# A change to a kernel

A Trainium2 kernel in Tile for eight cores. Each change is traced through the code before it is run; then its result is given, and at the end why.

## The inputs

From the reference program:

~~~python
kernel_name = 'mk_conv_preact_d2_conv_nchw512_6dc32e'
_drawn_inputs = setup_float32
def setup_float32(seed: int = 0):
    np.random.seed(seed)
    _w = jnp.asarray
    def _rec_inputs():
        import jax
        import jax.numpy as jnp
        _gk = jax.random.key(0)
        x = -9.26e-05 + 0.9999 * jax.random.normal(jax.random.fold_in(_gk, 1), (32, 512, 48, 48), jnp.float32)
        return x
    x = _rec_inputs()
    def _L0_conv_setup():
        import jax, jax.numpy as jnp
        import numpy as np
        K = 3
        M = 4
        key = jax.random.key(0)
        ks = jax.random.split(key, 10)
        N, C, H, W = (32, 512, 48, 48)
        Cm = C // M
        P = 512
        sc = 0.05
        x = jax.random.normal(ks[0], (N, C, H, W), jnp.float32)
        Wc = jax.random.normal(ks[1], (Cm, C), jnp.float32) * sc
        bc = jax.random.normal(ks[2], (Cm,), jnp.float32) * sc
        Wkk = jax.random.normal(ks[3], (K * K,), jnp.float32) * sc
        bkk = jax.random.normal(ks[4], (K * K,), jnp.float32) * sc
        Wck = jax.random.normal(ks[5], (Cm, 2), jnp.float32) * sc
        bck = jax.random.normal(ks[6], (Cm,), jnp.float32) * sc
        b_ad = jax.random.normal(ks[7], (Cm,), jnp.float32) * sc
        Wf = jax.random.normal(ks[8], (P, Cm), jnp.float32) * sc
        bf = jax.random.normal(ks[9], (P,), jnp.float32) * sc
        return {'x': x, 'Wc': Wc, 'bc': bc, 'Wkk': Wkk, 'bkk': bkk, 'Wck': Wck, 'bck': bck, 'b_ad': b_ad, 'Wf': Wf, 'bf': bf}
    _L0_conv_all = _L0_conv_setup()
    _L0_conv_in = {k: v for k, v in _L0_conv_all.items() if k in ('Wc', 'bc', 'Wkk', 'bkk', 'Wck', 'bck', 'b_ad', 'Wf', 'bf', )}
    del _L0_conv_all
    def _L1_conv_setup():
        import jax, jax.numpy as jnp
        import numpy as np
        key = jax.random.key(0)
        k1, k2 = jax.random.split(key)
        B, Cin, Cout, K, H, W = (32, 16, 16, 3, 256, 256)
        x = jax.random.normal(k1, (1, B * Cin, H, W), dtype=jnp.float32)
        kernels = jax.random.normal(k2, (B * Cout, Cin, K, K), dtype=jnp.float32)
        return {'x': x, 'kernels': kernels, 'batch_size': B}
    _L1_conv_all = _L1_conv_setup()
    _L1_conv_in = {k: v for k, v in _L1_conv_all.items() if k in ('kernels', )}
    del _L1_conv_all
    return {
        "x": x,
        "L0_conv_Wc": _L0_conv_in["Wc"],
        "L0_conv_bc": _L0_conv_in["bc"],
        "L0_conv_Wkk": _L0_conv_in["Wkk"],
        "L0_conv_bkk": _L0_conv_in["bkk"],
        "L0_conv_Wck": _L0_conv_in["Wck"],
        "L0_conv_bck": _L0_conv_in["bck"],
        "L0_conv_b_ad": _L0_conv_in["b_ad"],
        "L0_conv_Wf": _L0_conv_in["Wf"],
        "L0_conv_bf": _L0_conv_in["bf"],
        "L1_conv_kernels": _L1_conv_in["kernels"],
    }
def setup_float32(seed=0):
    import zlib
    import numpy as np
    out = dict(_drawn_inputs(seed))
    spreads = {}
    factors = {'L0_conv_bc': 8.0,
     'L0_conv_Wkk': 64.0,
     'L0_conv_bkk': 27.782,
     'L0_conv_b_ad': 44.279,
     'L0_conv_bf': 24.515}
    for name, (base, spread) in spreads.items():
        noise = np.random.default_rng([zlib.crc32(name.encode()), seed]).standard_normal(out[name].shape)
        drawn = base * np.exp(spread * noise) if base else spread * noise
        out[name] = jnp.asarray(drawn.astype(out[name].dtype))
    for name, factor in factors.items():
        out[name] = (out[name] * factor).astype(out[name].dtype)
    return out
def setup_inputs():
    return {k: jnp.asarray(v).astype(jnp.bfloat16) for k, v in setup_float32(0).items()}
~~~

## The kernel

This version passes the check below.

~~~python
import concourse.bass as bass
import concourse.tile as tile
from concourse import mybir
from concourse.libnrt import (
    PhysicalAddress,
    get_dma_mask_from_physical,
    logical_to_physical_core_id,
)
BF = mybir.dt.bfloat16
F32 = mybir.dt.float32
ALU = mybir.AluOpType
ACT = mybir.ActivationFunctionType
AX = mybir.AxisListType
ENG = mybir.EngineType
NS = 4
NB = 4
HW = 2304
CH = [(0, 10), (10, 10), (20, 10), (30, 10), (40, 8)]
TAPS = [(-1, -1), (-1, 0), (-1, 1), (0, -1), (0, 1), (1, -1), (1, 0), (1, 1), (0, 0)]
def pieces(s, b):
    if b:
        return ((0, 3),)
    return ((0, 1), (1, 3)) if s else ((0, 1), (1, 2), (2, 3))
def input_shard_spec():
    return {"x": (("core_a", "core_b", "hbm"), None, None, None)}
def _select(nc, t, pattern, conds, base_val):
    nc.gpsimd.memset(t, base_val)
    for base, mult, steps in conds:
        nc.gpsimd.affine_select(t, t, [[s, n] for s, n in zip(steps, pattern)], ALU.is_ge, 0.0, base=base,
                                channel_multiplier=mult)
def kernel(tc, ins, outs):
    nc = tc.nc
    out = outs[0]
    x = ins["x"]
    from contextlib import ExitStack
    with ExitStack() as es:
        wp = es.enter_context(tc.sbuf_pool(name="wts", bufs=1))
        xp = es.enter_context(tc.sbuf_pool(name="xp", bufs=1))
        sp = es.enter_context(tc.sbuf_pool(name="work", bufs=1))
        st = es.enter_context(tc.sbuf_pool(name="stat", bufs=2))
        rp = es.enter_context(tc.sbuf_pool(name="recv", bufs=1))
        su = es.enter_context(tc.sbuf_pool(name="setup", bufs=1))
        psA = psL = es.enter_context(tc.psum_pool(name="psA", bufs=6))
        psS = es.enter_context(tc.psum_pool(name="psS", bufs=2))
        slots = [[rp.tile([128, HW], BF, name=f"slot{c}_{i}") for i in range(2)] for c in range(1, 8)]
        _compute(tc, nc, ins, x, wp, xp, sp, st, su, psA, psL, psS, out, slots)
def _compute(tc, nc, ins, x, wp, xp, sp, st, su, psA, psL, psS, out, slots, exchange=True):
        X = [[xp.tile([128, HW], BF, name=f"X{s}_{b}") for b in range(NB)] for s in range(NS)]
        def load(s):
            for b in range(NB):
                nc.sync.dma_start(X[s][b][:], x[s, b * 128:(b + 1) * 128].rearrange("c h w -> c (h w)"))
        lr = su.tile([1, 2, 9], BF, name="lr")
        wr = su.tile([33, 256], BF, name="wr")
        W3 = su.tile([65, 128], BF, name="W3")
        nc.gpsimd.memset(W3[:], 0.0)
        ones_f = wp.tile([128, 1], F32, name="ones_f")
        nc.vector.memset(ones_f[:], 1.0)
        warm = wp.tile([128, 1], F32, name="warm")
        nc.scalar.activation(warm[:], ones_f[:], ACT.Abs_reciprocal_sqrt)
        nc.scalar.dma_start(lr[:, 0, :], ins["L0_conv_Wkk"][:].unsqueeze(0))
        nc.scalar.dma_start(lr[:, 1, :], ins["L0_conv_bkk"][:].unsqueeze(0))
        load(0)
        for j in range(2):
            nc.sync.dma_start(wr[32 * j:32 * j + 1, :], ins["L0_conv_Wck"].rearrange("o j -> (o j)").unsqueeze(0))
        nc.sync.dma_start(W3[64:65, :], ins["L0_conv_bck"][:].unsqueeze(0))
        wc_sb = su.tile([128, 512], BF, name="wc_sb")
        nc.sync.dma_start(wc_sb[:], ins["L0_conv_Wc"][:, :])
        k_sb = su.tile([128, 4, 144], BF, name="k_sb")
        nc.sync.dma_start(k_sb[:], ins["L1_conv_kernels"].rearrange("(b p) i k l -> p b (i k l)", p=128))
        wf_sb = su.tile([128, 4, 128], BF, name="wf_sb")
        nc.sync.dma_start(wf_sb[:], ins["L0_conv_Wf"].rearrange("(b p) c -> p b c", p=128))
        vr = wp.tile([6, 128], BF, name="vr")
        nc.sync.dma_start(vr[0:1, :], ins["L0_conv_bc"][:].unsqueeze(0))
        nc.sync.dma_start(vr[1:2, :], ins["L0_conv_b_ad"][:].unsqueeze(0))
        nc.sync.dma_start(vr[2:6, :], ins["L0_conv_bf"].rearrange("(b p) -> b p", p=128))
        for s in range(1, NS):
            load(s)
        eps = wp.tile([128, 1], F32, name="eps")
        nc.vector.memset(eps[:], 1e-5)
        ones_r = wp.tile([1, 16], BF, name="ones_r")
        nc.vector.memset(ones_r[:], 1.0)
        identb = wp.tile([128, 128], BF, name="identb")
        G16 = wp.tile([128, 8, 16], F32, name="G16")
        Gn = wp.tile([128, 128], F32, name="Gn")
        bd = wp.tile([128, 4, 16], BF, name="bd")
        bd2 = su.tile([128, 4, 16], BF, name="bd2")
        s64 = wp.tile([128, 64], BF, name="s64")
        hm = wp.tile([128, 2], F32, name="hm")
        L = su.tile([65, 9, 12], BF, name="L")
        with tc.manual_schedule(engines={ENG.Pool}):
            _select(nc, identb[:], [128], [(0, 1, [-1]), (0, -1, [1])], 1.0)
            _select(nc, G16[:], [8, 16], [(0, 1, [-16, 0]), (15, -1, [16, 0])], 1.0 / 16.0)
            nc.gpsimd.memset(L[:], 0.0)
            nc.gpsimd.memset(L[32:33].rearrange("p t k -> p (t k)")[:, 1:108:13], 1.0)
            nc.gpsimd.memset(L[64:65, :, 11:12], 1.0)
            nc.gpsimd.tensor_scalar(bd2[:], G16[:, 4:8, :], 16.0, None, op0=ALU.mult)
            nc.gpsimd.tensor_scalar(bd[:], G16[:, 0:4, :], 16.0, None, op0=ALU.mult)
            nc.gpsimd.tensor_tensor(bd[:], bd[:], bd2[:], ALU.add)
            fpad = [wp.tile([128, 50, 50], BF, name=f"fpad{i}") for i in range(2)]
            nc.gpsimd.memset(fpad[0][:, 0:50:49, :], 0.0)
            nc.gpsimd.memset(fpad[0][:, 1:49, 0:50:49], 0.0)
            nc.gpsimd.tensor_tensor(s64[:], identb[:, 0:64], identb[:, 64:128], ALU.add)
            nc.gpsimd.tensor_scalar(Gn[:], G16[:].rearrange("p a b -> p (a b)"), 1.0 / 2304.0, None, op0=ALU.mult)
            _select(nc, hm[:], [2], [(0, 1, [-64]), (63, -1, [64])], 1.0)
            nc.gpsimd.tensor_copy(L[0:1, :, 0:1], lr[:, 0, :].unsqueeze(2))
            nc.gpsimd.tensor_copy(L[0:1, :, 10:11], lr[:, 1, :].unsqueeze(2))
            for j in range(2):
                nc.gpsimd.tensor_copy(W3[32 * j:32 * j + 1, :], wr[32 * j:32 * j + 1, j:256:2])
            KE = su.tile([128, 4, 9, 4, 16], BF, name="KE")
            for b in range(NB):
                kv = k_sb[:, b, :].rearrange("p (i t) -> p t i", t=9)
                nc.gpsimd.tensor_copy(KE[:, b], kv.unsqueeze(2).broadcast_to([128, 9, 4, 16]))
            nc.gpsimd.memset(fpad[1][:, 0:50:49, :], 0.0)
            nc.gpsimd.memset(fpad[1][:, 1:49, 0:50:49], 0.0)
        gsT = [wp.tile([12, 128], BF, name=f"gsT{i}") for i in range(2)]
        for g in gsT:
            nc.vector.memset(g[:], 1.0)
        vf = wp.tile([128, 6], F32, name="vf")
        bc, bad, bf = vf[:, 0:1], vf[:, 1:2], vf[:, 2:6]
        WcT = wp.tile([128, 4, 128], BF, name="WcT")
        WfT = wp.tile([128, 4, 128], BF, name="WfT")
        R = wp.tile([12, 9, 128], BF, name="R")
        L1W = wp.tile([128, 4, 9, 64], BF, name="L1W")
        ksum = su.tile([128, 4, 16], BF, name="ksum")
        kse = su.tile([128, 4, 4, 16], BF, name="kse")
        KS2 = wp.tile([128, 4, 2, 64], BF, name="KS2")
        def setup_w(which):
            src, dst = ((wc_sb[:].rearrange("p (b c) -> p b c", b=4), WcT), (wf_sb[:], WfT))[which]
            pt = psA.tile([128, 4, 128], BF, name="pt", tag="A")
            for b in range(NB):
                nc.tensor.transpose(pt[:, b, :], src[:, b, :], identb[:])
            nc.scalar.copy(dst[:], pt[:])
        def setup_v():
            pv = psS.tile([128, 6], BF, name="pv", tag="S")
            nc.tensor.transpose(pv[:], vr[:], identb[0:6, 0:6])
            nc.vector.tensor_copy(vf[:], pv[:])
        prs = []
        def setup_r_mm():
            for t in range(3):
                pr = psL.tile([12, 3, 128], F32, name="pr", tag="A")
                for u in range(3):
                    nc.tensor.matmul(pr[:, u, :], L[:, 3 * t + u, :], W3[:], start=True, stop=True)
                prs.append(pr)
        def setup_r_ev():
            for t in range(3):
                nc.scalar.copy(R[:, 3 * t:3 * t + 3, :], prs[t][:])
        def keep_warm(n):
            pw = psA.tile([128, 512], F32, name="pw", tag="A")
            for _ in range(n):
                nc.tensor.matmul(pw[:, 0:128], identb[:], identb[:], start=True, stop=True)
        bdv = bd[:].rearrange("p g i -> p (g i)")
        order = [(dy + 1) * 3 + dx + 1 for (dy, dx) in TAPS]
        pas = {}
        def setup_l1_mm(b):
            pa = psL.tile([128, 8, 64], F32, name="pa", tag="A")
            pc = psS.tile([128, 64], F32, name="pc", tag="S")
            kv = KE[:, b].rearrange("p t g i -> p t (g i)")
            for t in range(9):
                for a in range(2):
                    dst = pc[64 * a:64 * a + 64, :] if t == 8 else pa[64 * a:64 * a + 64, t, :]
                    nc.tensor.matmul(dst, kv[:, order[t], :], identb[:, 64 * a:64 * a + 64], start=True, stop=True,
                                     tile_position=(0, 64 * a))
            pas[b] = (pa, pc)
        def setup_l1_ev(b):
            pa, pc = pas[b]
            nc.vector.tensor_tensor(L1W[:, b, 8, :], pc[:], bdv, ALU.mult)
            nc.vector.tensor_tensor(L1W[:, b, 0:8, :], pa[:], bdv.unsqueeze(1).broadcast_to([128, 8, 64]), ALU.mult)
        def setup_ks_sum():
            with nc.allow_low_precision("the bias matmul takes bf16 tap sums"):
                nc.vector.reduce_sum(ksum[:].rearrange("p b i -> p (b i)"),
                                     k_sb[:].rearrange("p b (i t) -> p (b i) t", t=9), axis=AX.X)
            nc.gpsimd.tensor_copy(kse[:], ksum[:].unsqueeze(2).broadcast_to([128, 4, 4, 16]))
        def setup_ks():
            pk = psL.tile([128, 4, 64], F32, name="pk", tag="A")
            for b in range(NB):
                for a in range(2):
                    nc.tensor.matmul(pk[64 * a:64 * a + 64, b, :], kse[:, b].rearrange("p g i -> p (g i)"),
                                     identb[:, 64 * a:64 * a + 64], start=True, stop=True, tile_position=(0, 64 * a))
            pas["ks"] = pk
        def setup_ks_ev():
            pk = pas["ks"]
            for a in range(2):
                nc.vector.scalar_tensor_tensor(KS2[:, :, a, :], pk[:], hm[:, a:a + 1],
                                               bdv.unsqueeze(1).broadcast_to([128, 4, 64]), ALU.mult, ALU.mult)
        G16f = G16[:].rearrange("p a b -> p (a b)")
        class S:
            pass
        def stats0():
            c = S()
            c.sv = st.tile([128, 4, 12], F32, name="sv")
            nc.vector.memset(c.sv[:, :, 2:3], 0.0)
            pms = []
            prev = []
            for b in range(NB):
                xt = X[0][b]
                jk = sp.tile([128, HW], BF, name="jk0", tag="xpad", bufs=4)
                nc.scalar.activation(jk[:], xt[:], ACT.Square, scale=1.0 / 48.0, accum_out=c.sv[:, b, 1:2])
                pm = psS.tile([128, 128], F32, name="pm0", tag="S")[:]
                for q in range(18):
                    nc.tensor.matmul(pm, identb[:], xt[:, q * 128:(q + 1) * 128], start=q == 0, stop=q == 17)
                pms.append(pm)
                ops = [op for _, op in maxops(c, xt, b)]
                ops[0]()
                if prev:
                    prev.pop(0)()
                ops[1]()
                if prev:
                    prev.pop(0)()
                    mean(c, pms[b - 1], b - 1)
                    prev.pop(0)()
                prev = ops[2:]
            prev.pop(0)()
            mean(c, pms[3], 3)
            prev.pop(0)()
            prev.pop(0)()
            return c
        def mean_mm(c, s, b, q0=0, q1=18):
            if b == 0 and q0 == 0:
                c.pm = psS.tile([128, 4, 128], F32, name="pm4", tag="S")
            for q in range(q0, q1):
                nc.tensor.matmul(c.pm[:, b, :], identb[:], X[s][b][:, q * 128:(q + 1) * 128], start=q == 0,
                                 stop=q == 17)
        def mean(c, pm, b):
            jk2 = sp.tile([128, 128], BF, name="jk2", tag="jk2")
            nc.vector.tensor_scalar(jk2[:], pm, 1.0 / 2304.0, 0.0, op0=ALU.mult, op1=ALU.add,
                                    accum_out=c.sv[:, b, 0:1])
        def maxops(c, xt, b):
            src = xt[:].rearrange("p (a r w) -> p a (r w)", a=3, r=16)
            mx = sp.tile([128, 3, 384], BF, name="mx", bufs=2)
            def first():
                nc.vector.tensor_tensor(mx[:], src[:, :, 0:384], src[:, :, 384:768], ALU.max)
            def half(n):
                return lambda: nc.vector.tensor_tensor(mx[:, :, 0:n], mx[:, :, 0:n], mx[:, :, n:2 * n], ALU.max)
            def last():
                nc.vector.tensor_reduce(c.sv[:, b, 3:12], mx[:, :, 0:48].rearrange("p a (c w) -> p a c w", c=3),
                                        axis=AX.X, op=ALU.max)
            return [(0.67, first), (0.4, half(192)), (0.3, half(96)), (0.2, half(48)), (0.25, last)]
        def stats_tasks(s):
            c = S()
            c.sv = st.tile([128, 4, 12], F32, name="sv")
            c.sx = st.tile([128, 1], F32, name="sx")
            dve, act = [], []
            for b in range(NB):
                xt = X[s][b]
                for k in range(2):
                    def square(xt=xt, b=b, k=k):
                        jk = sp.tile([128, 1152], BF, name="jk", tag="jk")
                        nc.scalar.activation(jk[:], xt[:, k * 1152:(k + 1) * 1152], ACT.Square, scale=1.0 / 48.0,
                                             accum_out=c.sv[:, b, 1 + k:2 + k])
                    act.append((1.1, square))
                if b == 3 and s > 1:
                    for acc, k in ((c.sv[:, 3, 0:1], 0), (c.sx[:], 1)):
                        def total(xt=xt, acc=acc, k=k):
                            jk = sp.tile([128, 1152], BF, name="jk", tag="jk")
                            nc.scalar.activation(jk[:], xt[:, k * 1152:(k + 1) * 1152], ACT.Copy, scale=1.0 / 2304.0,
                                                 accum_out=acc)
                        act.append((1.1, total))
                box = []
                def start(xt=xt, b=b, box=box):
                    box.extend(op for _, op in maxops(c, xt, b))
                    box[0]()
                dve.append((0.67, start))
                for i, us in ((1, 0.4), (2, 0.3), (3, 0.2), (4, 0.25)):
                    dve.append((us, lambda i=i, box=box: box[i]()))
            return c, dve, act
        def norm(s, c, between=None):
            pg = psS.tile([128, 4, 3], F32, name="pg", tag="S")
            nc.tensor.matmul(pg[:], G16f, c.sv[:, :, 0:3], start=True, stop=True)
            if between:
                between()
            gm = st.tile([128, 4, 3], F32, name="gm")
            c.cv = st.tile([128, 4, 10], BF, name="cv")
            nc.vector.tensor_copy(gm[:], pg[:])
            nv = st.tile([128, 4], F32, name="nv")
            nc.vector.tensor_tensor(nv[:], gm[:, :, 0], gm[:, :, 0], ALU.mult)
            nc.vector.tensor_tensor(gm[:, :, 1], gm[:, :, 1], gm[:, :, 2], ALU.add)
            nc.vector.tensor_tensor(c.cv[:, :, 0], c.sv[:, :, 0], gm[:, :, 0], ALU.subtract)
            nc.vector.tensor_tensor(nv[:], nv[:], gm[:, :, 1], ALU.subtract)
            rstd = st.tile([128, 4], F32, name="rstd")
            nc.scalar.activation(rstd[:], nv[:], ACT.Abs_reciprocal_sqrt, scale=-1.0, bias=eps[:])
            nc.vector.tensor_tensor(c.cv[:, :, 1:10], c.sv[:, :, 3:12], gm[:, :, 0:1].broadcast_to([128, 4, 9]),
                                    ALU.subtract)
            c.nmb = st.tile([128, 2, 4], BF, name="nmb")
            nc.vector.tensor_scalar(c.nmb[:, 0, :], gm[:, :, 0], -1.0, None, op0=ALU.mult)
            c.Wcs = st.tile([128, 4, 128], BF, name="Wcs")
            for b in range(NB):
                nc.vector.tensor_scalar(c.Wcs[:, b, :], WcT[:, b, :], rstd[:, b:b + 1], None, op0=ALU.mult)
            nc.vector.scalar_tensor_tensor(c.nmb[:, 1, :], gm[:, :, 0], -1.0, c.nmb[:, 0, :], ALU.mult, ALU.subtract)
        def fbias(s, c):
            pf = psS.tile([128, 1], F32, name="pf", tag="S")
            for b in range(NB):
                for k in range(2):
                    nc.tensor.matmul(pf[:], c.Wcs[:, b, :], c.nmb[:, k, b:b + 1], start=(b == 0 and k == 0),
                                     stop=(b == NB - 1 and k == 1))
            c.fb = st.tile([128, 1], F32, name="fb")
            nc.vector.tensor_tensor(c.fb[:], pf[:], bc, ALU.add)
        def pooled(s, c):
            gT = gsT[s % 2]
            pq = psS.tile([128, 132], F32, name="pq", tag="S")
            for b in range(NB):
                nc.tensor.matmul(pq[0:10, 0:128], c.cv[:, b, :], c.Wcs[:, b, :], start=b == 0, stop=False)
            nc.tensor.matmul(pq[0:10, 0:128], ones_r[0:1, 0:10], vr[0:1, :], start=False, stop=True)
            nc.scalar.activation(gT[0:10, :], pq[0:10, 0:128], ACT.Relu)
        def fconv_mm(s, c, ci):
            r0, nr = CH[ci]
            pA = psA.tile([128, nr, 48], F32, name="pA", tag="A")
            for b in range(NB):
                nc.tensor.matmul(pA[:], c.Wcs[:, b, :], X[s][b][:, r0 * 48:(r0 + nr) * 48], start=b == 0,
                                 stop=b == NB - 1)
            return pA
        def fconv_ev(s, c, ci, pA):
            r0, nr = CH[ci]
            nc.scalar.activation(fpad[s % 2][:, 1 + r0:1 + r0 + nr, 1:49], pA[:], ACT.Relu, bias=c.fb[:])
        def dynw(s, c, t):
            if t == 0:
                c.dW = st.tile([128, 9, 128], BF, name="dW", tag="dW", bufs=1)
            pd = psL.tile([128, 3, 128], F32, name="pd", tag="A")
            nc.tensor.matmul(pd[:], gsT[s % 2][:], R[:, 3 * t:3 * t + 3, :], start=True, stop=True)
            nc.vector.tensor_scalar(c.dW[:, 3 * t:3 * t + 3, :], pd[:], 0.0, None, op0=ALU.max)
        SQ = (((0, 20), (20, 10), (30, 10), (40, 8)), ((0, 20), (20, 20), (40, 8)), ((0, 20), (20, 28)),
              ((0, 20), (20, 28)))
        def f1(s, c, b, i):
            r0, nr = CH[i]
            pX = psL.tile([128, nr, 48], F32, name="pX", tag="A")
            nc.tensor.matmul(pX[:], WfT[:, b, :], c.y[:, r0:r0 + nr, :], start=True, stop=True)
            nc.vector.scalar_tensor_tensor(
                c.xpad[b][:, 1 + r0:1 + r0 + nr, 1:49], pX[:], bf[:, b:b + 1],
                X[s][b][:, r0 * 48:(r0 + nr) * 48].rearrange("p (r w) -> p r w", w=48),
                ALU.add, ALU.add, accum_out=c.s1[b][:, i:i + 1])
        def sq(s, c, b, j):
            r0, nr = SQ[b][j]
            jk = sp.tile([128, nr, 48], BF, name="jk3", tag="jk")
            nc.scalar.activation(jk[:], c.xpad[b][:, 1 + r0:1 + r0 + nr, 1:49], ACT.Square,
                                 accum_out=c.s1[b][:, 5 + j:6 + j])
        def dyn_mm(s, c, i, between):
            r0, nr = CH[i]
            fp = fpad[s % 2]
            pA = psA.tile([128, nr, 48], F32, name="pY", tag="A")
            for t in range(9):
                dy, dx = t // 3, t % 3
                nc.tensor.matmul(pA[:], c.dW[:, t, :], fp[:, r0 + dy:r0 + dy + nr, dx:dx + 48], start=t == 0,
                                 stop=t == 8)
                if t == 5:
                    between()
            nc.scalar.activation(c.y[:, r0:r0 + nr, :], pA[:], ACT.Identity, bias=bad)
        def norm1_a(s, c, b):
            s1 = c.s1[b]
            pg1 = psS.tile([128, 9], F32, name="pg1", tag="S")
            e = 5 + len(SQ[b])
            nc.tensor.matmul(pg1[:, 0:e], Gn[:], s1[:, 0:e], start=True, stop=True)
            m1 = st.tile([128, 2], F32, name="m1")
            nc.vector.reduce_sum(m1[:, 0:1], pg1[:, 0:5], axis=AX.X)
            nc.vector.reduce_sum(m1[:, 1:2], pg1[:, 5:e], axis=AX.X)
            nv1 = st.tile([128, 1], F32, name="nv1")
            nc.vector.scalar_tensor_tensor(nv1[:], m1[:, 0:1], m1[:, 0:1], m1[:, 1:2], ALU.mult, ALU.subtract)
            xpad = c.xpad[b]
            nc.scalar.activation(xpad[:, 0:50:49, :], m1[:, 0:1].unsqueeze(2).broadcast_to([128, 2, 50]), ACT.Copy)
            r1 = st.tile([128, 1], F32, name="r1")
            nc.scalar.activation(r1[:], nv1[:], ACT.Abs_reciprocal_sqrt, scale=-1.0, bias=eps[:])
            nc.scalar.activation(xpad[:, 1:49, 0:50:49], m1[:, 0:1].unsqueeze(2).broadcast_to([128, 48, 2]), ACT.Copy)
            c.n1[b] = (m1, r1)
        def norm1_b(s, c, b):
            m1, r1 = c.n1[b]
            KW = st.tile([128, 9, 64], BF, name="KW")
            nc.vector.tensor_scalar(KW[:, 0:8, :], L1W[:, b, 0:8, :], r1[:], None, op0=ALU.mult)
            nc.vector.scalar_tensor_tensor(KW[:, 8, :], L1W[:, b, 8, :], r1[:], s64[:], ALU.mult, ALU.add)
            nc.vector.scalar_tensor_tensor(m1[:, 0:1], m1[:, 0:1], -1.0, r1[:], ALU.mult, ALU.mult)
            mr = st.tile([128, 2], BF, name="mr")
            nc.vector.tensor_copy(mr[:, 0:1], m1[:, 0:1])
            nc.vector.tensor_tensor(mr[:, 1:2], m1[:, 0:1], mr[:, 0:1], ALU.subtract)
            c.kw[b] = (KW, mr)
        def conv1(s, c, b, hooks):
            xpad = c.xpad[b]
            KW, mr = c.kw[b]
            nb1 = st.tile([128, 2], F32, name="nb1")
            for k in range(3):
                pl = [psL.tile([128, 8, 48], F32, name=f"pl{a}", tag="A") for a in range(2)]
                for t, (dy, dx) in enumerate(TAPS):
                    for a in range(2):
                        for h in range(2):
                            r0 = 24 * h + 8 * k + 1 + dy
                            nc.tensor.matmul(
                                pl[a][64 * h:64 * h + 64], KW[64 * a:64 * a + 64, t, :],
                                xpad[64 * a:64 * a + 64, r0:r0 + 8, 1 + dx:49 + dx],
                                start=t == 0, stop=t == 8, tile_position=(64 * a, 64 * h))
                if k == 0:
                    pbz = psS.tile([128, 2], F32, name="pbz", tag="S")
                    for a in range(2):
                        for h in range(2):
                            for j in range(2):
                                nc.tensor.matmul(pbz[64 * h:64 * h + 64, a:a + 1], KS2[:, b, a, :], mr[:, j:j + 1],
                                                 start=j == 0, stop=j == 1, tile_position=(0, 64 * h))
                    nc.vector.tensor_copy(nb1[:], pbz[:])
                for a in range(2):
                    p0, p1 = next(p for p in pieces(s, b) if p[0] <= k < p[1])
                    at = p0 * 768 + (a * (p1 - p0) + k - p0) * 384
                    o = X[s][b][:, at:at + 384].rearrange("p (r w) -> p r w", w=48)
                    if (a + k) % 2 == 0 and (b % 2 or k):
                        nc.vector.tensor_scalar(o, pl[a][:], nb1[:, a:a + 1], None, op0=ALU.add)
                    else:
                        nc.scalar.activation(o, pl[a][:], ACT.Identity, bias=nb1[:, a:a + 1])
                hooks[k]()
        class Background:
            def __init__(self):
                self.q = ([], [])
                self.owed = [0.0, 0.0]
            def fill(self, dve, act):
                self.q = (dve, act)
                self.owed = [0.0, 0.0]
            def __call__(self, *us):
                for i in range(2):
                    self.owed[i] += us[i]
                    while self.q[i] and self.owed[i] > 0:
                        t, op = self.q[i].pop(0)
                        self.owed[i] -= t
                        op()
        bg = Background()
        def f_chunk(s, c, i):
            p = fconv_mm(s, c, i)
            if i == 0:
                fbias(s, c)
            fconv_ev(s, c, i, p)
            if i == 1:
                pooled(s, c)
        with tc.manual_schedule(engines={ENG.PE, ENG.DVE, ENG.Activation, ENG.Pool}):
            c = stats0()
            keep_warm(10)
            setup_w(0)
            setup_w(1)
            setup_v()
            setup_l1_mm(0)
            keep_warm(6)
            def gap():
                setup_r_mm()
                keep_warm(12)
            norm(0, c, gap)
            setup_l1_ev(0)
            setup_r_ev()
            setup_ks_sum()
            for i in range(5):
                f_chunk(0, c, i)
                if i >= 2:
                    dynw(0, c, i - 2)
            n, dve, act = stats_tasks(1)
            bg.fill(dve, act)
            for s in range(NS):
                c.y = sp.tile([128, 48, 48], BF, name="y", tag="y")
                c.xpad = [sp.tile([128, 50, 50], BF, name="xpad", tag="xpad", bufs=4) for b in range(NB)]
                c.s1 = [st.tile([128, 9], F32, name="s1", bufs=5) for b in range(NB)]
                c.n1, c.kw = {}, {}
                for i in range(5):
                    def behind(i=i):
                        if i >= 1:
                            for b in range(2):
                                f1(s, c, b, i - 1)
                    dyn_mm(s, c, i, behind)
                    if i >= 2:
                        sq(s, c, 0, i - 2)
                    if i == 3:
                        sq(s, c, 1, 0)
                    if i < 4:
                        bg(0.8, (1.1, 1.1, 0.5 if s else 0, 0)[i])
                if n:
                    mean_mm(n, s + 1, 0, 0, 9)
                else:
                    keep_warm(9)
                f1(s, c, 0, 4)
                sq(s, c, 0, 3)
                f1(s, c, 1, 4)
                f1(s, c, 2, 0)
                if n:
                    mean_mm(n, s + 1, 0, 9, 18)
                else:
                    keep_warm(9)
                norm1_a(s, c, 0)
                sq(s, c, 1, 1)
                sq(s, c, 1, 2)
                if s == 0:
                    setup_l1_mm(1)
                    setup_ks()
                elif n:
                    mean_mm(n, s + 1, 1)
                else:
                    keep_warm(16)
                norm1_b(s, c, 0)
                f1(s, c, 2, 1)
                if s == 0:
                    setup_ks_ev()
                    setup_l1_ev(1)
                def h00():
                    f1(s, c, 2, 2)
                    f1(s, c, 2, 3)
                    norm1_a(s, c, 1)
                    sq(s, c, 2, 0)
                    if n and s:
                        mean_mm(n, s + 1, 2)
                def h01():
                    norm1_b(s, c, 1)
                    f1(s, c, 2, 4)
                    sq(s, c, 2, 1)
                    if s == 0:
                        bg(0, 1.1)
                def h02():
                    if s == 0:
                        setup_l1_mm(2)
                        setup_l1_ev(2)
                    else:
                        f1(s, c, 3, 0)
                        f1(s, c, 3, 1)
                        if n:
                            for b in range(3):
                                mean(n, n.pm[:, b, :], b)
                    bg(0.6, 1.1)
                def h10():
                    if s == 0:
                        norm1_a(s, c, 2)
                        f1(s, c, 3, 0)
                        bg(0.6, 1.1)
                    else:
                        f1(s, c, 3, 2)
                        norm1_a(s, c, 2)
                        f1(s, c, 3, 3)
                        sq(s, c, 3, 0)
                        bg(0.6, 0)
                def h11():
                    norm1_b(s, c, 2)
                    if s == 0:
                        f1(s, c, 3, 1)
                        bg(0.4, 1.1)
                    else:
                        f1(s, c, 3, 4)
                        sq(s, c, 3, 1)
                        bg(0.4, 0)
                def h12():
                    if s == 0:
                        for i in range(2, 5):
                            f1(s, c, 3, i)
                        sq(s, c, 3, 0)
                        setup_l1_mm(3)
                        sq(s, c, 3, 1)
                        setup_l1_ev(3)
                        mean_mm(n, s + 1, 1)
                        mean_mm(n, s + 1, 2)
                    else:
                        bg(0.8, 1.1)
                def h20():
                    if s == 0:
                        mean_mm(n, s + 1, 3)
                        norm1_a(s, c, 3)
                        for b in range(4):
                            mean(n, n.pm[:, b, :], b)
                        bg(0.5, 0.6)
                    else:
                        norm1_a(s, c, 3)
                        bg(0.9, 1.1)
                def h21():
                    norm1_b(s, c, 3)
                    bg(0.9, 1.1)
                def h22():
                    bg(99, 99)
                    if n and s:
                        nc.vector.tensor_tensor(n.sv[:, 3, 0:1], n.sv[:, 3, 0:1], n.sx[:], ALU.add)
                def h30():
                    if n:
                        norm(s + 1, n)
                        bg(0.7, 1.1)
                def h31():
                    if n:
                        f_chunk(s + 1, n, 0)
                        bg(0.4, 1.1)
                def h32():
                    if n:
                        f_chunk(s + 1, n, 1)
                        bg(0.4, 0.6)
                        f_chunk(s + 1, n, 2)
                        dynw(s + 1, n, 0)
                        bg(0.4, 0.6)
                        f_chunk(s + 1, n, 3)
                        dynw(s + 1, n, 1)
                        bg(0.4, 0.5)
                        f_chunk(s + 1, n, 4)
                        dynw(s + 1, n, 2)
                conv1(s, c, 0, (h00, h01, h02))
                conv1(s, c, 1, (h10, h11, h12))
                conv1(s, c, 2, (h20, h21, h22))
                if s + 2 < NS:
                    nn, dve, act = stats_tasks(s + 2)
                    bg.fill(dve, act)
                else:
                    nn = None
                    bg.fill([], [])
                conv1(s, c, 3, (h30, h31, h32))
                c, n = n, nn
        if not exchange:
            return
        def piece(t, p):
            return t[:, p[0] * 768:p[1] * 768]
        def store_slot(n, b, t, p):
            dst = out[n, b * 128:(b + 1) * 128].rearrange("c (h r) w -> c h (r w)", h=2)
            nc.sync.dma_start(dst[:, :, p[0] * 384:p[1] * 384], piece(t, p).rearrange("p (h j) -> p h j", h=2))
        def store(n, b, t, p):
            for h in range(2):
                lo = h * 1152
                dst = out[n, b * 128:(b + 1) * 128].rearrange("(a c) r w -> c a (r w)", a=2)
                nc.sync.dma_start(dst[:, :, lo + p[0] * 384:lo + p[1] * 384], piece(t[64 * h:64 * h + 64], p).rearrange("p (a j) -> p a j", a=2))
        allslots = [t[:] for pair in slots for t in pair]
        with tc.collective(replica_groups=[list(range(8))], sems=30, shared_outs=allslots) as cc:
            credit = cc.sems[0:2]
            def arr(r, b, j):
                return cc.sems[2 + (r - 1) * 4 + (b % 2) * 3 + j]
            for arm in tc.SwitchCoreId([ENG.Pool, ENG.SP], n=512):
                rank = arm.logical % 8
                base = arm.logical - rank
                def addr(r):
                    phys = logical_to_physical_core_id(base + r, arm.node_id_4)
                    return PhysicalAddress.from_phys(phys, node_id=arm.node_id_4)
                me = addr(rank)
                if rank == 0:
                  with tc.manual_schedule(engines={ENG.Pool, ENG.SP}):
                    for i in range(NS * NB):
                        s, b = divmod(i, NB)
                        for j, p in enumerate(pieces(s, b)):
                            store(s, b, X[s][b], p)
                            for c in range(1, 8):
                                pa = addr(c)
                                slot = slots[c - 1][i % 2]
                                inc = bin(get_dma_mask_from_physical(pa.phys, me.phys)).count("1")
                                cc.wait_inc(arr(c, b, j), 4 * inc, acquire=[piece(slot[:], p)])
                                store_slot(c * NS + s, b, slot[:], p)
                                if i + 2 < NS * NB and j == len(pieces(s, b)) - 1:
                                    cc.remote_sem_update(credit[i % 2], pid=pa.pnc, routing_id=pa.rid,
                                                         dma_engine_mask=get_dma_mask_from_physical(me.phys, pa.phys),
                                                         release=[slot[:]])
                else:
                    z = addr(0)
                    mask = get_dma_mask_from_physical(me.phys, z.phys)
                    back = bin(get_dma_mask_from_physical(z.phys, me.phys)).count("1")
                    for i in range(NS * NB):
                        s, b = divmod(i, NB)
                        if i >= 2:
                            cc.wait_inc(credit[i % 2], back, block_collective=True)
                        for j, p in enumerate(pieces(s, b)):
                            n = (p[1] - p[0]) * 384
                            for a in range(2):
                                for h in range(2):
                                    to = slots[rank - 1][i % 2][64 * a:64 * a + 64, p[0] * 768 + h * n:][:, 0:n]
                                    at = X[s][b][64 * h:64 * h + 64, p[0] * 768 + a * n:][:, 0:n]
                                    cc.remote_dma(to, at, remote_sem=arr(rank, b, j), pid=z.pnc, routing_id=z.rid,
                                                  dma_engine_mask=mask)
~~~

## The check

Each version is built for the chip and then run in the instruction-level simulator with its race detector on. The run must end, and the outputs must be finite and agree with the reference within bounds. A version can fail by a data race, a semaphore race, a deadlock, NaN or inf, wrong values, a read of memory that it has not written, or a refusal by the build. The simulator fills memory that was never written with NaN and refuses most reads of bytes that still belong to an earlier tile. Tile gives a tile its slot at its first write; tiles of one tag take their slots in the order in which the code first writes them, while other ready work may be reordered; a deadlock over slots is found when the kernel is built.

## Change 1, to the kernel above

~~~diff
--- before.py
+++ after.py
@@ -20,7 +20,7 @@
 def pieces(s, b):
     if b:
         return ((0, 3),)
-    return ((0, 1), (1, 3)) if s else ((0, 1), (1, 2), (2, 3))
+    return ((0, 1), (1, 2), (2, 3))
 def input_shard_spec():
     return {"x": (("core_a", "core_b", "hbm"), None, None, None)}
 def _select(nc, t, pattern, conds, base_val):
@@ -216,7 +216,7 @@
             return c
         def mean_mm(c, s, b, q0=0, q1=18):
             if b == 0 and q0 == 0:
-                c.pm = psS.tile([128, 4, 128], F32, name="pm4", tag="S")
+                c.pm = psS.tile([128, 3, 128], F32, name="pm3", tag="S")
             for q in range(q0, q1):
                 nc.tensor.matmul(c.pm[:, b, :], identb[:], X[s][b][:, q * 128:(q + 1) * 128], start=q == 0,
                                  stop=q == 17)
@@ -248,8 +248,16 @@
                         nc.scalar.activation(jk[:], xt[:, k * 1152:(k + 1) * 1152], ACT.Square, scale=1.0 / 48.0,
                                              accum_out=c.sv[:, b, 1 + k:2 + k])
                     act.append((1.1, square))
-                if b == 3 and s > 1:
+                if b == 3:
                     for acc, k in ((c.sv[:, 3, 0:1], 0), (c.sx[:], 1)):
+                        def vtotal(xt=xt, acc=acc, k=k):
+                            mx = sp.tile([128, 3, 384], BF, name="mx", bufs=2)
+                            nc.vector.tensor_scalar(mx[:].rearrange("p a j -> p (a j)"),
+                                                    xt[:, k * 1152:(k + 1) * 1152], 1.0 / 2304.0, 0.0, op0=ALU.mult,
+                                                    op1=ALU.add, accum_out=acc)
+                        if s == 1:
+                            dve.append((1.3, vtotal))
+                            continue
                         def total(xt=xt, acc=acc, k=k):
                             jk = sp.tile([128, 1152], BF, name="jk", tag="jk")
                             nc.scalar.activation(jk[:], xt[:, k * 1152:(k + 1) * 1152], ACT.Copy, scale=1.0 / 2304.0,
@@ -378,7 +386,7 @@
                 for t, (dy, dx) in enumerate(TAPS):
                     for a in range(2):
                         for h in range(2):
-                            r0 = 24 * h + 8 * k + 1 + dy
+                            r0 = (16 * k + 8 * h if len(pieces(s, b)) == 3 else 24 * h + 8 * k) + 1 + dy
                             nc.tensor.matmul(
                                 pl[a][64 * h:64 * h + 64], KW[64 * a:64 * a + 64, t, :],
                                 xpad[64 * a:64 * a + 64, r0:r0 + 8, 1 + dx:49 + dx],
@@ -437,12 +445,13 @@
             setup_l1_ev(0)
             setup_r_ev()
             setup_ks_sum()
+            n, dve, act = stats_tasks(1)
+            bg.fill(dve, act)
             for i in range(5):
                 f_chunk(0, c, i)
                 if i >= 2:
                     dynw(0, c, i - 2)
-            n, dve, act = stats_tasks(1)
-            bg.fill(dve, act)
+                    bg(0.7, 0)
             for s in range(NS):
                 c.y = sp.tile([128, 48, 48], BF, name="y", tag="y")
                 c.xpad = [sp.tile([128, 50, 50], BF, name="xpad", tag="xpad", bufs=4) for b in range(NB)]
@@ -478,6 +487,7 @@
                 if s == 0:
                     setup_l1_mm(1)
                     setup_ks()
+                    setup_l1_mm(2)
                 elif n:
                     mean_mm(n, s + 1, 1)
                 else:
@@ -487,6 +497,7 @@
                 if s == 0:
                     setup_ks_ev()
                     setup_l1_ev(1)
+                    setup_l1_ev(2)
                 def h00():
                     f1(s, c, 2, 2)
                     f1(s, c, 2, 3)
@@ -501,10 +512,7 @@
                     if s == 0:
                         bg(0, 1.1)
                 def h02():
-                    if s == 0:
-                        setup_l1_mm(2)
-                        setup_l1_ev(2)
-                    else:
+                    if s:
                         f1(s, c, 3, 0)
                         f1(s, c, 3, 1)
                         if n:
@@ -545,9 +553,8 @@
                         bg(0.8, 1.1)
                 def h20():
                     if s == 0:
-                        mean_mm(n, s + 1, 3)
                         norm1_a(s, c, 3)
-                        for b in range(4):
+                        for b in range(3):
                             mean(n, n.pm[:, b, :], b)
                         bg(0.5, 0.6)
                     else:
@@ -558,7 +565,7 @@
                     bg(0.9, 1.1)
                 def h22():
                     bg(99, 99)
-                    if n and s:
+                    if n:
                         nc.vector.tensor_tensor(n.sv[:, 3, 0:1], n.sv[:, 3, 0:1], n.sx[:], ALU.add)
                 def h30():
                     if n:
@@ -596,13 +603,15 @@
         def piece(t, p):
             return t[:, p[0] * 768:p[1] * 768]
         def store_slot(n, b, t, p):
-            dst = out[n, b * 128:(b + 1) * 128].rearrange("c (h r) w -> c h (r w)", h=2)
-            nc.sync.dma_start(dst[:, :, p[0] * 384:p[1] * 384], piece(t, p).rearrange("p (h j) -> p h j", h=2))
+            dst = out[n, b * 128:(b + 1) * 128].rearrange("c r w -> c (r w)")
+            for lo, hi in (((0, 1152), (1152, 2304)) if p == (0, 3) else ((p[0] * 768, p[1] * 768),)):
+                nc.sync.dma_start(dst[:, lo:hi], t[:, lo:hi])
         def store(n, b, t, p):
+            dst = out[n, b * 128:(b + 1) * 128].rearrange("(a c) r w -> c a (r w)", a=2)
             for h in range(2):
-                lo = h * 1152
-                dst = out[n, b * 128:(b + 1) * 128].rearrange("(a c) r w -> c a (r w)", a=2)
-                nc.sync.dma_start(dst[:, :, lo + p[0] * 384:lo + p[1] * 384], piece(t[64 * h:64 * h + 64], p).rearrange("p (a j) -> p a j", a=2))
+                lo, m = (h * 1152, 1152) if p == (0, 3) else (p[0] * 768 + h * 384, 384)
+                nc.sync.dma_start(dst[:, :, lo:lo + m],
+                                  piece(t[64 * h:64 * h + 64], p).rearrange("p (a j) -> p a j", a=2))
         allslots = [t[:] for pair in slots for t in pair]
         with tc.collective(replica_groups=[list(range(8))], sems=30, shared_outs=allslots) as cc:
             credit = cc.sems[0:2]
~~~

### Trace

1. The hunks, in order.
   - `pieces`: three pieces for b = 0 at every s. Touches the `arr` semaphores, the layout of X, and the slots.
   - `mean_mm`: tile `pm3`, [128, 3, 128] F32, psS tag "S".
   - `stats_tasks`: b = 3 totals also for s = 1, on DVE, through tag `mx`; accumulates to `c.sv[:, 3, 0:1]` and `c.sx`.
   - `conv1`: `r0` is 16k + 8h where there are three pieces.
   - `stats_tasks(1)` and `bg.fill` move before the f_chunk loop, with `bg(0.7, 0)` in it.
   - `setup_l1_mm(2)` moves from h02 to directly after `setup_ks()`; `setup_l1_ev(2)` moves after `setup_l1_ev(1)`.
   - h20: `mean_mm(n, s + 1, 3)` is gone and `mean` runs for b < 3.
   - h22: the add of `n.sx` also happens at s = 0.
   - `store_slot` and `store`: new address forms.

2. Do three pieces for every b = 0 fit the semaphores? `arr` is 2 + (r-1)*4 + (b%2)*3 + j. For even b, j = 0..2 uses offsets 0, 1, 2; odd b uses offset 3. For r = 7 the largest is 2 + 24 + 3 = 29, inside `sems=30`. j = 0 is shared by i = 0 and i = 2, but i = 2 sends only after `cc.wait_inc(credit[i % 2], back...)`, which rank 0 issues after its `wait_inc` on the last piece of i = 0. j = 1 and 2 recur at i = 0, 4, 8, 12, behind the same credits. Nothing collides.

3. Does the new layout agree from end to end? For b = 0, k = 1: conv rows are 16 + 8h .. 24 + 8h. The write position is `at` = 768 + (a + 0)*384 on partitions 64h. `remote_dma` has n = 384, takes X[64h.., 768 + a*384] and puts it at slot[64a.., 768 + h*384]. The slot therefore holds rows 16..31 contiguously at 768..1535, and `store_slot` copies 768:1536 straight. `store` on rank 0 uses lo = 768 + h*384, m = 384, with a piece of [64, 2, 384]. For (0, 3): n = 1152, the slot holds rows 24h at h*1152, and both halves are copied. The largest r0 is 32 + 8 + 1 + 1 = 42, and 42 + 8 = 50 fits `xpad`; the smallest is 0. The addresses agree.

4. Does anything still index `pm[:, 3]`? `mean_mm` is called with b = 0, 1, 2 in every iteration, and both `mean` loops run over range(3). 3*128*4 = 1536 bytes is less than one 2 KiB bank. Channel block 3's sum at s = 0's next sample comes from `vtotal`: two 1152-column halves, scaled by 1/2304, into `sv[:, 3, 0:1]` and `sx`, added in h22 after `bg(99, 99)` and before `norm(s + 1, n)` in h30. For s = 1, `continue` skips `total`, so no second write of the accumulator. `mx` is [128, 3, 384], 1152 elements, matching the half; source and output are SBUF bf16 on DVE, legal.

5. Does the earlier `stats_tasks(1)` break tag order? It calls `tile()` only; the `sv` slots are two and hold samples 0 and 1. `mx` is two deep; each task queue pops in order, and `vtotal` comes between the b = 2 `last` and the b = 3 `start`. X[1] comes from `load(s)` before. This closes.

6. Now the moved `setup_l1_mm(2)`. Is a psS slot available? `psS` has bufs=2 and every tile there uses tag "S": `pm3`, `pg1`, `pc`, `pbz`, `pg`, `pf`, `pq`. At s = 0, code order of first writes after the dyn_mm loop:
   - `mean_mm(n, 1, 0, 0, 9)` writes `pm3`: slot 0. Its later accesses are `mean_mm(n, 1, 1)` and `(n, 1, 2)` in h12 and the `mean` reads in h20, so slot 0 is held until h20.
   - `norm1_a(s, c, 0)` writes `pg1`: slot 1, freed by the two `reduce_sum`.
   - `setup_l1_mm(1)` writes `pc` at t = 8: slot 1 again. Its only reader is `nc.vector.tensor_tensor(L1W[:, b, 8, :], pc[:], bdv, ALU.mult)` in `setup_l1_ev(1)`.
   - `setup_ks()` writes `pk`, tag "A".
   - `setup_l1_mm(2)` writes a second `pc` at t = 8: it needs a tag "S" slot. Slot 0 is `pm3`, slot 1 is the first `pc`. It must wait for `setup_l1_ev(1)`.

7. Can `setup_l1_ev(1)` run while PE waits there? DVE order after `norm1_a(0)` is `norm1_b(s, c, 0)`, then the evacuation of `f1(s, c, 2, 1)`, then `setup_ks_ev()`, then `setup_l1_ev(1)`. The evacuation of f1 reads `pX`, which PE writes by `nc.tensor.matmul(pX[:], WfT[:, b, :], c.y[...])`. In PE's code order that matmul comes after all of `setup_l1_mm(2)`, its t = 8 matmuls included. So: PE's `pc` for b = 2 waits for DVE's `setup_l1_ev(1)`; that stands behind DVE's f1(2, 1) add; that add waits for PE's f1(2, 1) matmul; that stands behind PE's `pc` matmuls. A closed cycle.

8. Could reordering open it? The block stands in `tc.manual_schedule(engines={ENG.PE, ENG.DVE, ENG.Activation, ENG.Pool})`, whose name and engine list indicate that these engines keep the code's order; its implementation is not printed. On the engines themselves the Trainium skill gives the tensor engine only a pull-ahead of weight loads, with matmuls in program order, and gives VectorE a strict FIFO, so the hardware does not open the cycle once the queues are laid out this way.

9. Could `pm3` release earlier? Its last reads are `mean(n, n.pm[:, b, :], b)` in h20, behind conv1 of block 0, far after the stuck point. Could the first `pc` release earlier? No other reader exists and nothing precedes `setup_l1_ev(1)`. In the old order `setup_l1_mm(2)` stood in h02, after `setup_l1_ev(1)` in code, with its evacuation directly after, so one slot beside the held one sufficed there.

10. Is tag "A" also short? pa(1), pk, pa(2) and f1's `pX` are four of six at that place, with f1(2, 0) already drained by DVE before. Tag "A" adds no second block, and the `pw` tiles of `keep_warm` are not written here since n exists.

11. Weighing: layout, semaphores and the new sums close. The slot cycle at s = 0 depends on no timing; it is met on every core, before any output or exchange. The only reservation is the unprinted meaning of `manual_schedule`. The forecast is a deadlock over the psS slots, found most likely when the kernel is built.

Verdict before the run: it deadlocks (chance of passing: 5 in 100).

### Result

The version deadlocked.

~~~text
concourse.bass_interp.DeadlockException: Deadlock detected!
Tile pc_725 (needed by I-742, InstMatmult from kernel.py::161) is waiting for a slot of tag 'S' of pool 'psS' (bufs=2); all of that tag's slots are held by pc_696, pm3_650.
If the tiles on a line above must be live at the same time, raise bufs= for their tag or give some of them another tag.
Core 0, ins I-743, InstMatmult from kernel.py::161 deadlocked waiting for instruction I-742, InstMatmult from kernel.py::161 to start in instruction I-743
Core 0, ins I-752, InstMatmult from kernel.py::333 deadlocked waiting for instruction I-743, InstMatmult from kernel.py::161 to start in instruction I-752
Core 0, ins I-753, InstTensorScalarPtr from kernel.py::334 deadlocked waiting for instruction I-752, InstMatmult from kernel.py::333 to complete in instruction I-753
Core 0, ins I-754, InstTensorScalarPtr from kernel.py::183 deadlocked waiting for instruction I-753, InstTensorScalarPtr from kernel.py::334 to start in instruction I-754
Core 0, ins I-755, InstTensorScalarPtr from kernel.py::183 deadlocked waiting for instruction I-754, InstTensorScalarPtr from kernel.py::183 to start in instruction I-755
Core 0, ins I-756, InstTensorTensor from kernel.py::166 deadlocked waiting for instruction I-755, InstTensorScalarPtr from kernel.py::183 to start in instruction I-756
Core 0, ins I-757, InstTensorTensor from kernel.py::167 deadlocked waiting for instruction I-756, InstTensorTensor from kernel.py::166 to start in instruction I-757
Core 0, ins I-758, InstTensorTensor from kernel.py::166 deadlocked waiting for instruction I-742, InstMatmult from kernel.py::161 to complete in instruction I-758
Core 0, ins I-758, InstTensorTensor from kernel.py::166 deadlocked waiting for instruction I-743, InstMatmult from kernel.py::161 to complete in instruction I-758
Core 0, ins I-758, InstTensorTensor from kernel.py::166 deadlocked waitin
~~~

## Trying a fix

Steps 6 and 7 found this fault: `pc_725` lacks a psS tag "S" slot while `pc_696` and `pm3_650` hold both, and I-743 to I-758 are the closed chain. A repair must supply a third bank; tag "A" has one spare, and the early matmuls stay.

~~~diff
--- before.py
+++ after.py
@@ -154,5 +154,5 @@
         def setup_l1_mm(b):
             pa = psL.tile([128, 8, 64], F32, name="pa", tag="A")
-            pc = psS.tile([128, 64], F32, name="pc", tag="S")
+            pc = (psL if b == 2 else psS).tile([128, 64], F32, name="pc", tag="A" if b == 2 else "S")
             kv = KE[:, b].rearrange("p t g i -> p t (g i)")
             for t in range(9):
~~~

Block 2's `pc` no longer needs a tag "S" slot, so PE reaches the f1(2, 1) matmul and DVE reaches `setup_l1_ev(1)`. Tag "A" then holds pa(1), pk, pa(2), pc(2) and `pX`, five of six; all drain before conv1 in code order. PSUM stays at eight banks. The remaining risk is a race or wrong values in the new layout or sums that the deadlock hid; traced addresses and semaphores make that small. Chance of passing: 88 in 100.

The patched version passed the check.

The run confirms that a separate bank for block 2's `pc` ends the deadlock, and that the whole change passes; the patched version was not run on a chip. It cures the fault and gives up only spare room in tag "A". "must supply a third bank" is too strong: later matmuls would also serve. "one spare" was two before the patch. "I-743 to I-758" omits I-742; I-757 and I-758 only hang on the circle.

## Why change 1 failed

Code and message give the rule: where PE and DVE keep code order, a PSUM tile's first write must not precede, on PE, a matmul behind which the DVE read that frees its slot is queued. Before the change `setup_l1_mm(2)` stood in h02, after `setup_l1_ev(1)`, so one slot beside `pm4` sufficed.

On a chip. The build stops while the instructions are being ordered, so no program exists and nothing reaches a chip.

The trace in hindsight. Steps 6 and 7 decided it.

Step 2 reaches a true end by an incomplete reason in "which rank 0 issues after its `wait_inc` on the last piece of i = 0": that `wait_inc` only declares a count and executes nothing on rank 0, so its place in the code holds the credit back only through `acquire=` and `release=`. The credit is ordered by `release=[slot[:]]` after the stores, which themselves wait through `acquire=`.

Step 4 is false in "called with b = 0, 1, 2 in every iteration": at s = 3 `n` is None, so there are three such iterations, s = 0 to 2.

Step 6's list of "every tile" omits `pv` and `pm0`; both come earlier. Its list of the later accesses of `pm3` omits `mean_mm(n, s + 1, 0, 9, 18)`, which does not change how long the slot is held.

Step 8 leaned on the unprinted meaning of `manual_schedule`; the result bears it out, since I-752 waits for I-743 to start.

Step 9 is false in "nothing precedes `setup_l1_ev(1)`": step 7 itself lists the DVE work queued before it, and that work closes the cycle.

Step 10 counted four of six tag "A" slots, which left room for the patched version to put `pc` there as a fifth.

To carry over. When a block that writes tiles of a pool is moved earlier in a manually ordered stretch, count the live tiles of each tag at its first write. If no slot is free, follow the last use that frees one back through its queue to see whether it waits, directly or through other engines, for an instruction queued behind that first write.
